# A change to a kernel

A Trainium2 kernel in Tile for eight cores. Each change is traced through the code before it is run; then its result is given, and at the end why.

## The inputs

From the reference program:

~~~python
kernel_name = 'mk_adaln_d1_jaxref_r8_e18a4b'
~~~

The reference program's inputs, by name, type and shape, before any split over the cores:

~~~text
L0_attn_x: bfloat16 [2, 1024, 256]
L0_attn_Wq: bfloat16 [256, 256]
L0_attn_Wk: bfloat16 [256, 256]
L0_attn_Wv: bfloat16 [256, 256]
L0_attn_Wg1: bfloat16 [256, 16]
L0_attn_Wg2: bfloat16 [16, 256]
L0_attn_bg2: bfloat16 [256]
L0_attn_Wgate: bfloat16 [256, 256]
L0_attn_norm_w: bfloat16 [16]
L0_attn_Wo: bfloat16 [256, 256]
L0_ffn_gate_w: bfloat16 [8, 256]
L0_ffn_expert_fc1: bfloat16 [8, 176, 256]
L0_ffn_expert_fc2: bfloat16 [8, 176, 256]
L0_ffn_expert_proj: bfloat16 [8, 256, 176]
L0_ffn_shared_fc1: bfloat16 [704, 256]
L0_ffn_shared_fc2: bfloat16 [704, 256]
L0_ffn_shared_proj: bfloat16 [256, 704]
L0_ffn_shared_gate_w: bfloat16 [1, 256]
L0_c: bfloat16 [2, 256]
L0_wmod: bfloat16 [256, 1536]
~~~

## The kernel

This version passes the check below. Parts that the changes do not touch are left out, as marked.

~~~python
import numpy as np
from concourse import bass, mybir
AF = mybir.ActivationFunctionType
ALU = mybir.AluOpType
AX = mybir.AxisListType
BF = mybir.dt.bfloat16
F32 = mybir.dt.float32
GROUPS = [list(range(8))]
EPS = 1e-5
C_ID = 0
C_U = 128
C_X0 = 256
C_X1 = 264
C_SU = 272
C_S1 = 400
C_BK = 528
C_RP = 656
C_CM = 784
C_ME = 848
C_N = 850
SEL_N = 17 * 128
def _tables():
# ... lines 23 to 49 left out
def input_shard_spec():
    e = ("core_a", "core_b", "hbm")
    return {
        "L0_attn_x": ("core_a", ("core_b", "hbm"), None),
        "L0_c": ("core_a", None),
        "L0_ffn_expert_fc1": (e, None, None),
        "L0_ffn_expert_fc2": (e, None, None),
        "L0_ffn_expert_proj": (e, None, None),
    }
def kernel(tc, ins, outs):
# ... lines 60 to 63 left out
    ctab_d = nc.inline_tensor(ctab.astype(ml_dtypes.bfloat16), name="ctab")
    sel_d = nc.inline_tensor(sel.astype(ml_dtypes.bfloat16), name="seltab")
    V, S, T, G = nc.vector, nc.scalar, nc.tensor, nc.gpsimd
    ET = mybir.EngineType
    with tc.sbuf_pool(name="sb", bufs=1) as sb, tc.psum_pool(name="ps", bufs=6) as pp, \
            tc.psum_pool(name="pso", bufs=1) as po, tc.sbuf_pool(name="wk", bufs=4) as wk, \
            tc.manual_schedule(engines={ET.PE, ET.Activation, ET.DVE, ET.Pool, ET.SP}):
        def ps(shape, name, dt=F32):
            return pp.tile(shape, dt, name=name, tag="ps")
        def sbt(shape, name, dt=BF):
            return sb.tile(shape, dt, name=name)
        mine = [sbt([128, 768], f"mine{i}") for i in range(2)]
        W = [sbt([128, 8, 768], f"W{i}") for i in range(2)]
        st = sbt([128, 66], "st", F32)
        ST = sbt([128, 8, 66], "ST", F32)
        yt = [sbt([128, 256], "y0"), sbt([128, 128], "y1a"), sbt([128, 128], "y1b")]
        YT = [sbt([128, 8, 256], f"Y{t}") for t in range(2)]
        with tc.collective(replica_groups=GROUPS, shared_outs=[W[0][:], W[1][:], ST[:], YT[0][:], YT[1][:]], sems=6) as cc:
            S.preload_act_table_set("natural_log_exp_and_others")
            D = nc.sync
# ... lines 84 to 97 left out
            bg2 = sbt([1, 256], "bg2")
            D.dma_start(out=bg2[:], in_=ins["L0_attn_bg2"][:].unsqueeze(0))
            def wload(key, name):
                t = sbt([128, 2, 256], name)
                D.dma_start(out=t[:], in_=ins[key].rearrange("(k p) n -> p k n", p=128))
                return t
            wk_ = wload("L0_attn_Wk", "wk_")
            fA = sbt([128, 2, 256], "fA")
            fB = sbt([128, 2, 256], "fB")
            pAB = sbt([128, 2, 256], "pAB")
            e1, e2 = ins["L0_ffn_expert_fc1"][0], ins["L0_ffn_expert_fc2"][0]
            D.dma_start(out=fA[:, 0, :], in_=e1[0:128, :])
            D.dma_start(out=fA[:, 1, :], in_=e2[0:128, :])
            D.dma_start(out=pAB[:, :, 0:176], in_=ins["L0_ffn_expert_proj"][0].rearrange("(k p) f -> p k f", p=128))
            wv = wload("L0_attn_Wv", "wv")
            D.dma_start(out=ct[:, 272:C_N], in_=ctab_d[:, 272:C_N])
            D.dma_start(out=wm[:, :, 512:1536], in_=wmd[:, :, 512:1536])
            wq = wload("L0_attn_Wq", "wq")
            wgate = wload("L0_attn_Wgate", "wgate")
            D.dma_start(out=fB[0:48, 0, :], in_=e1[128:176, :])
            D.dma_start(out=fB[0:48, 1, :], in_=e2[128:176, :])
            gw = sbt([9, 256], "gw")
            D.dma_start(out=gw[0:8, :], in_=ins["L0_ffn_gate_w"][:, :])
            D.dma_start(out=gw[8:9, :], in_=ins["L0_ffn_shared_gate_w"][:, :])
            nw = sbt([16, 1], "nw")
            D.dma_start(out=nw[:], in_=ins["L0_attn_norm_w"][:].unsqueeze(1))
            wo = wload("L0_attn_Wo", "wo")
# ... lines 125 to 156 left out
            PD = po.tile([128, 512], F32, name="PD", tag="O0")
            def dummy(n, N=512, to=None):
                to = ps([128, 512], "PE") if to is None else to
                for _ in range(n):
                    T.matmul(to[:, 0:N], dm[:, 0:128], dm[:, 0:N], start=True, stop=True)
            dummy(9, to=PD)
            bs = sbt([128, 2, 6], "bs", F32)
            mv = sbt([128, 2, 2], "mv", F32)
            ce = sbt([128, 2], "ce", F32)
            S.activation(ce[:], cT[:], AF.Exp, scale=-1.0)
            for t in range(2):
                V.bn_stats(out=bs[:, t, :], in_=x[:, t, :])
# ... lines 169 to 185 left out
            G.tensor_copy(out=idf[:], in_=idn)
            def modcol(b0, name):
                m = ps([128, 4], "pm")
                for j in range(4):
                    for k in range(2):
                        T.matmul(m[:, j:j + 1], wm[:, k, b0 + 128 * j:b0 + 128 * j + 128], sT[:, k:k + 1], start=(k == 0), stop=(k == 1))
                o = sbt([128, 4], name, F32)
                V.tensor_copy(out=o[:, 0:2], in_=m[:, 0:2])
                V.tensor_scalar(out=o[:, 2:4], in0=m[:, 2:4], scalar1=1.0, scalar2=None, op0=ALU.add)
                return o
            m1 = modcol(0, "m1")
            wgp = ps([16, 2, 128], "wgp", BF)
            for k in range(2):
                T.transpose(wgp[:, k, :], wg1[:, k, :], idn)
            wg1T = sbt([16, 2, 128], "wg1T")
            S.activation(wg1T[:], wgp[:], AF.Copy, scale=-1.0)
            xT = ps([128, 2, 256], "xT", BF)
            for t in range(2):
                for k in range(2):
                    T.transpose(xT[:, k, t * 128:t * 128 + 128], xn[:, t, k * 128:k * 128 + 128], idn)
            wgf = ps([128, 2, 256], "wgf")
            for k in range(2):
                T.matmul(wgf[:, k, :], wg1T[:, k, :], wg2[:], start=True, stop=True)
            Wg = sbt([128, 2, 256], "Wg")
            nz = [ps([128, 256], f"nz{t}") for t in range(2)]
            for t in range(2):
                T.matmul(nz[t][:], nrow[:], bg2[:], start=True, stop=False)
            dummy(1, to=PD)
            hT = sbt([128, 2, 256], "hT")
            V.tensor_scalar(out=hT[:, 0, :], in0=xT[:, 0, :], scalar1=m1[:, 2:3], scalar2=m1[:, 0:1], op0=ALU.mult, op1=ALU.add)
            S.activation(hT[:, 1, :], xT[:, 1, :], AF.Identity, scale=m1[:, 3:4], bias=m1[:, 1:2])
            V.tensor_copy(out=Wg[:, 0, :], in_=wgf[:, 0, :])
            S.copy(out=Wg[:, 1, :], in_=wgf[:, 1, :])
            for t in range(2):
                for k in range(2):
                    T.matmul(nz[t][:], hT[:, k, t * 128:t * 128 + 128], Wg[:, k, :], start=False, stop=(k == 1))
            uu = sbt([128, 2, 256], "uu", F32)
            sp = sbt([128, 2, 256], "sp")
            for t in range(2):
                V.tensor_scalar(out=uu[:, t, :], in0=nz[t][:], scalar1=40.0, scalar2=None, op0=ALU.min)
            for t in range(2):
                S.activation(uu[:, t, :], uu[:, t, :], AF.Exp)
                S.activation(uu[:, t, :], uu[:, t, :], AF.Ln, bias=1.0)
            kt = ps([128, 2, 256], "kt")
            for t in range(2):
                for k in range(2):
                    T.matmul(kt[:, t, :], hT[:, k, t * 128:t * 128 + 128], wk_[:, k, :], start=(k == 0), stop=(k == 1))
            tA = ps([128, 768], "tA", BF)
            for i in range(2):
                for k in range(2):
                    T.transpose(tA[:, (2 * i + k) * 128:(2 * i + k) * 128 + 128], fA[:, i, k * 128:k * 128 + 128], idn)
            for k in range(2):
                T.transpose(tA[:, 512 + 128 * k:640 + 128 * k], pAB[:, k, 0:128], idn)
            vp = ps([128, 2, 256], "vp")
            for t in range(2):
                for k in range(2):
                    T.matmul(vp[:, t, :], hT[:, k, t * 128:t * 128 + 128], wv[:, k, :], start=(k == 0), stop=(k == 1))
            V.tensor_copy(out=mine[0][:], in_=tA[:])
            for t in range(2):
                V.tensor_tensor(out=sp[:, t, :], in0=uu[:, t, :], in1=nz[t][:], op=ALU.max)
            vt = sbt([128, 2, 256], "vt")
            S.copy(out=vt[:], in_=vp[:])
            ga_s = sbt([128, 2, 256], "ga_s", F32)
            ga_a = sbt([128, 2, 256], "ga_a", F32)
            gax = sbt([128, 2, 256], "gax", F32)
            H = ps([128, 2, 256], "H")
            T.matmul(H[:, 0, :], ct[:, C_SU:C_SU + 128], sp[:, 0, :], start=True, stop=False)
            T.matmul(H[:, 0, :], ct[:, C_S1:C_S1 + 128], sp[:, 1, :], start=False, stop=True)
            T.matmul(H[:, 1, :], ct[:, C_SU:C_SU + 128], sp[:, 1, :], start=True, stop=True)
            Mp = ps([128, 66], "Mp")
            for k in range(2):
# ... lines 257 to 259 left out
            for k in range(2):
                for t in range(2):
                    T.matmul(gt[k][:, t * 128:t * 128 + 128], sp[:, t, k * 128:k * 128 + 128], ct[:, C_U:C_U + 128], start=True, stop=True)
                for t in range(2):
                    cx = C_X0 if t == 0 else C_X1
                    T.matmul(gt[k][:, 256:264], sp[:, t, k * 128:k * 128 + 128], ct[:, cx:cx + 8], start=(t == 0), stop=(t == 1))
            kT = ps([128, 2, 256], "kT")
            for m in range(2):
                for k in range(2):
                    T.matmul(kT[:, m, :], wk_[:, k, m * 128:m * 128 + 128], hT[:, k, :], start=(k == 0), stop=(k == 1))
            eH = sbt([128, 2, 256], "eH", F32)
            Ke = sbt([128, 2, 256], "Ke")
            for t in range(2):
                S.activation(eH[:, t, :], H[:, t, :], AF.Exp)
            for t in range(2):
                V.tensor_tensor(out=Ke[:, t, :], in0=kt[:, t, :], in1=eH[:, t, :], op=ALU.mult)
            S.activation(st[:, 64:66], Mp[:, 64:66], AF.Exp)
            for k in range(2):
                for t in range(2):
                    for r in range(4):
                        c0 = k * 128 + 32 * r
                        T.matmul(Mp[32 * r:32 * r + 32, 32 * k:32 * k + 32], Ke[:, t, c0:c0 + 32], vt[:, t, c0:c0 + 32], start=(t == 0), stop=(t == 1))
            for e in range(2):
                G.tensor_copy(out=Vz[:, e].rearrange("p t (h e v) -> p (t h) e v", e=2, v=16)[:, :, e, :],
                              in_=vt[:].rearrange("p t (h e v) -> p (t h) e v", e=2, v=16)[:, :, e, :])
            eG = sbt([128, 2, 264], "eG", F32)
            eN = sbt([128, 2, 256], "eN", F32)
            Kh = sbt([128, 2, 256], "Kh")
            Qh = sbt([128, 2, 256], "Qh")
            for k in range(2):
                S.activation(eN[:, k, :], gt[k][:, 0:256], AF.Exp, scale=-1.0)
            V.tensor_tensor(out=Kh[:, 0, :], in0=kT[:, 0, :], in1=eN[:, 0, :], op=ALU.mult)
            V.tensor_tensor(out=st[:, 0:64].rearrange("p (k e v) -> p k e v", k=2, e=2), in0=Mp[:, 0:64].rearrange("p (k e v) -> p k e v", k=2, e=2),
                            in1=me[:].unsqueeze(1).unsqueeze(3).to_broadcast([128, 2, 2, 16]), op=ALU.mult)
            incS = cc.remote_dma_broadcast_einops(ST[:], st[:], remote_sem=cc.sems[1], repeat="R p f -> S p R f")
            incA = cc.remote_dma_broadcast_einops(W[0][:], mine[0][:], remote_sem=cc.sems[0], repeat="R p f -> S p R f")
            V.tensor_tensor(out=Kh[:, 1, :], in0=kT[:, 1, :], in1=eN[:, 1, :], op=ALU.mult)
            qT = ps([128, 2, 256], "qT")
            for m in range(2):
                for k in range(2):
                    T.matmul(qT[:, m, :], wq[:, k, m * 128:m * 128 + 128], hT[:, k, :], start=(k == 0), stop=(k == 1))
            for k in range(2):
                S.activation(eG[:, k, :], gt[k][:], AF.Exp)
            kp = ps([128, 2, 256], "kp", BF)
            for k in range(2):
                for t in range(2):
                    T.transpose(kp[:, t, k * 128:k * 128 + 128], Kh[:, k, t * 128:t * 128 + 128], idn)
            for k in range(2):
                V.tensor_tensor(out=Qh[:, k, :], in0=qT[:, k, :], in1=eG[:, k, 0:256], op=ALU.mult)
            Kt = sbt([128, 2, 256], "Kt")
            S.copy(out=Kt[:], in_=kp[:])
            Qe = sbt([128, 2, 2, 256], "Qe")
            V.tensor_scalar(out=Qe[:, 0], in0=Qh[:], scalar1=me[:, 0:1], scalar2=None, op0=ALU.mult)
            V.tensor_scalar(out=Qe[:, 1], in0=Qh[:], scalar1=me[:, 1:2], scalar2=None, op0=ALU.mult)
            fq = sbt([128, 3, 2, 2], "fq", F32)
            G.tensor_tensor(out=fq[:], in0=eG[:, :, 256:259].rearrange("p k c -> p c k").unsqueeze(3).to_broadcast([128, 3, 2, 2]),
                            in1=me[:].unsqueeze(1).unsqueeze(1).to_broadcast([128, 3, 2, 2]), op=ALU.mult)
            gp = ps([128, 2, 256], "gp")
            for m in range(2):
                for k in range(2):
                    T.matmul(gp[:, m, :], wgate[:, k, m * 128:m * 128 + 128], hT[:, k, :], start=(k == 0), stop=(k == 1))
            ge = sbt([128, 2, 256], "ge", F32)
            gl = sbt([128, 2, 256], "gl", F32)
            S.copy(out=gl[:], in_=gp[:])
            S.activation(ge[:], gl[:], AF.Relu, bias=c40[:])
            S.activation(ge[:], ge[:], AF.Exp, scale=-1.0, bias=c40[:])
            tB = ps([128, 768], "tB", BF)
            for i in range(2):
                for k in range(2):
                    T.transpose(tB[:, (2 * i + k) * 128:(2 * i + k) * 128 + 128], fB[:, i, k * 128:k * 128 + 128], idn)
            for k in range(2):
                T.transpose(tB[:, 512 + 128 * k:640 + 128 * k], pAB[:, k, 128:256], idn)
            KV = [ps([128, 2, 2, 32], f"KV{cp}") for cp in range(2)]
            for t in range(2):
                for k in range(2):
                    for cp in range(2):
                        if t + cp == 2:
                            continue
                        P = slice(64 * cp, 64 * cp + 64)
# ... lines 339 to 347 left out
            AT = [ps([128, 2, 2, 2, 64], f"AT{r}") for r in range(4)]
            for t in range(2):
                for cp in range(2):
                    c0 = 128 * t + 64 * cp
                    for k in range(2):
                        for r in range(4):
                            T.matmul(AT[r][64 * cp:64 * cp + 64, t, k, :, :], Kh[32 * r:32 * r + 32, k, c0:c0 + 64],
                                     Qe[32 * r:32 * r + 32, :, k, c0:c0 + 64], start=True, stop=True)
            gab = ps([128, 2, 256], "gab")
            for i, b0 in enumerate((512, 1280)):
                for k in range(2):
                    T.matmul(gab[:, i, :], sTb[:, k, :], wm[:, k, b0:b0 + 256], start=(k == 0), stop=(k == 1))
            Sr = sbt([128, 3, 2, 32], "Sr")
            G.tensor_tensor(out=Sr[:].rearrange("p c k (e v) -> p (c k e) v", v=16), in0=Ts[:].rearrange("p c k (e v) -> p (c k e) v", v=16),
                            in1=fq[:].rearrange("p c k e -> p (c k e)").unsqueeze(2).to_broadcast([128, 12, 16]), op=ALU.mult)
            cm = ct[:, C_CM:C_CM + 64]
            Am = sbt([128, 4, 8, 64], "Am")
            Ae = sbt([128, 2, 8, 64], "Ae")
            cmb = cm.unsqueeze(1).to_broadcast([128, 8, 64])
            for r in (3, 2):
                S.copy(out=Ae[:, r - 2], in_=AT[r][:].rearrange("p t k e l -> p (t k e) l"))
            G.tensor_tensor(out=Am[:, 3], in0=Ae[:, 1], in1=cmb, op=ALU.mult)
            for r in (0, 1):
                V.tensor_tensor(out=Am[:, r], in0=AT[r][:].rearrange("p t k e l -> p (t k e) l"), in1=cmb, op=ALU.mult)
            V.tensor_tensor(out=Am[:, 2], in0=Ae[:, 0], in1=cmb, op=ALU.mult)
            S.copy(out=mine[1][:], in_=tB[:])
            incB = cc.remote_dma_broadcast_einops(W[1][:], mine[1][:], remote_sem=cc.sems[2], repeat="R p f -> S p R f")
            S.activation(ge[:], ge[:], AF.Ln, bias=1.0)
            S.activation(ge[:], ge[:], AF.Exp, scale=-1.0)
            S.activation(ga_a[:], gab[:], AF.Abs, scale=2.0)
            Qg = sbt([128, 2, 256], "Qg")
            for k in range(2):
                G.tensor_tensor(out=Qg[:, k, :].rearrange("p (c t l) -> p c t l", t=2, c=2), in0=Qh[:, k, :].rearrange("p (t c l) -> p c t l", t=2, c=2),
                                in1=eG[:, k, 260:264].rearrange("p (t c) -> p c t", t=2).unsqueeze(3).to_broadcast([128, 2, 2, 64]), op=ALU.mult)
            O = [po.tile([128, 2, 128], F32, name=f"O{t}", tag=f"O{t}") for t in range(2)]
            def av(r):
                for t in range(2):
                    for k in range(2):
                        for e in range(2):
                            for cp in range(2):
                                P = slice(64 * cp, 64 * cp + 64)
                                T.matmul(O[cp][32 * r:32 * r + 32, k, 64 * t:64 * t + 64], Vz[P, e, t, k * 128 + 32 * r:k * 128 + 32 * r + 32],
                                         Am[P, r, t * 4 + k * 2 + e, :], start=(t == 0 and k == 0 and e == 0), stop=False)
# ... lines 391 to 394 left out
            for c in range(1, 4):
                t, cp = c // 2, c % 2
                for k in range(2):
                    for r in range(4):
                        R = slice(32 * r, 32 * r + 32)
                        T.matmul(O[cp][R, k, 64 * t:64 * t + 64], Sr[R, c - 1, k, :], Qh[R, k, 128 * t + 64 * cp:128 * t + 64 * cp + 64], start=False, stop=False)
            wH = sbt([128, 256], "wH")
            wHp = sbt([64, 256], "wHp")
            tHH = ps([128, 2, 256], "tHH", BF)
            tH = tHH[:, 0, :].rearrange("p (a f) -> p a f", f=64)
            for i in range(2):
                for k in range(2):
                    T.transpose(tH[:, 2 * i + k, :], fH[:, i, k * 128:k * 128 + 128], idn[0:64, 0:64])
            for k in range(2):
                T.transpose(tHH[0:64, 1, 128 * k:128 * k + 128], pH[:, k, :], idn)
            nwp = ps([128, 1], "nwp")
            T.matmul(nwp[:], ct[0:16, C_RP:C_RP + 128], nw[:], start=True, stop=True)
            gwp = ps([128, 2, 16], "gwp", BF)
            for k in range(2):
                T.transpose(gwp[:, k, 0:9], gw[:, k * 128:k * 128 + 128], idn[0:9, 0:9])
            m2 = modcol(768, "m2")
            gwT = sbt([128, 2, 9], "gwT", F32)
            V.tensor_copy(out=gwT[:], in_=gwp[:, :, 0:9])
            gwm = sbt([128, 2, 9], "gwm", F32)
            V.tensor_tensor(out=gwm[:], in0=gwT[:], in1=m2[:, 2:4].unsqueeze(2).to_broadcast([128, 2, 9]), op=ALU.mult)
            nwf = sbt([128, 1], "nwf", F32)
            V.tensor_copy(out=nwf[:], in_=nwp[:])
            dummy(2)
            cc.wait_inc(cc.sems[1], incS, acquire=[ST[:]])
            V.tensor_copy(out=Tq[:, 1:4, :], in_=ST[:, bass.ds(base, 3), :])
            for j in (2, 3):
                for k in range(2):
                    V.scalar_tensor_tensor(out=Tq[:, j, 32 * k:32 * k + 32], in0=Tq[:, j - 1, 32 * k:32 * k + 32], scalar=Tq[:, j, 64 + k:65 + k],
                                           in1=Tq[:, j, 32 * k:32 * k + 32], op0=ALU.mult, op1=ALU.add)
            S0b = sbt([128, 2, 32], "S0b")
            V.tensor_copy(out=S0b[:].rearrange("p k f -> p (k f)").unsqueeze(1), in_=Tq[:, bass.ds(quart, 1), 0:64])
            for t in range(2):
                for k in range(2):
                    for r in range(4):
                        R = slice(32 * r, 32 * r + 32)
                        T.matmul(O[t][R, k, :], S0b[R, k, :], Qg[R, k, t * 128:t * 128 + 128], start=False, stop=(k == 1))
            S.copy(out=wH[:], in_=tHH[:, 0, :])
            gs = sbt([128, 2, 256], "gs")
            V.scalar_tensor_tensor(out=gs[:], in0=gl[:], scalar=nwf[:], in1=ge[:], op0=ALU.mult, op1=ALU.mult)
            V.tensor_scalar(out=ga_s[:], in0=gab[:], scalar1=0.0, scalar2=0.5, op0=ALU.is_ge, op1=ALU.subtract)
            V.scalar_tensor_tensor(out=gax[:], in0=ga_a[:], scalar=0.5, in1=ga_s[:], op0=ALU.max, op1=ALU.mult)
            wog = sbt([128, 2, 256], "wog")
            G.tensor_tensor(out=wog[:], in0=wo[:], in1=gax[:, 0:1, :].to_broadcast([128, 2, 256]), op=ALU.mult)
            V.tensor_tensor(out=wHp[:], in0=tHH[0:64, 1, :], in1=gax[0:64, 1, :], op=ALU.mult)
            cc.wait_inc(cc.sems[0], incA, acquire=[W[0][:]])
            cc.wait_inc(cc.sems[2], incB, acquire=[W[1][:]])
            for w in range(2):
                for r0 in (0, 4):
                    G.tensor_tensor(out=W[w][:, r0:r0 + 4, 512:768], in0=W[w][:, r0:r0 + 4, 512:768],
                                    in1=gax[:, 1:2, :].to_broadcast([128, 4, 256]), op=ALU.mult)
            sq = sbt([128, 2, 2, 128], "sq")
            rr = sbt([128, 2, 2, 128], "rr", F32)
# ... lines 452 to 464 left out
            for t in range(2):
                V.tensor_tensor(out=og0[:, t].rearrange("p k (u l) -> p k u l", u=2), in0=O[t][:].rearrange("p k (u l) -> p k u l", u=2),
                                in1=gs[:].rearrange("p k (u c l) -> p c k u l", u=2, c=2)[:, t], op=ALU.mult)
            ssl = []
            for t in range(2):
                ss = ps([128, 2, 128], "ss")
                ssl.append(ss)
                for k in range(2):
                    T.matmul(ss[:, k, :], ct[:, C_BK:C_BK + 128], sq[:, t, k, :], start=True, stop=True)
            for t in range(2):
                S.activation(rr[:, t], ssl[t][:], AF.Ln, bias=eps[:])
# ... lines 476 to 484 left out
            for t in range(2):
                V.tensor_tensor(out=og[:, t], in0=og0[:, t], in1=rb[:, t], op=ALU.mult)
                At = ps([128, 256], "At")
                Atl.append(At)
                for k in range(2):
                    T.matmul(At[:], og[:, t, k, :], wog[:, k, :], start=(k == 0), stop=(k == 1))
            dummy(6)
            b2 = sbt([128, 2, 6], "b2", F32)
            def rstd2(t):
                V.bn_aggr(out=mv2[:, t, :], in_=b2[:, t, :])
                S.activation(rs2[:, t:t + 1], mv2[:, t, 1:2], AF.Ln, bias=eps[:])
                S.activation(rs2[:, t:t + 1], rs2[:, t:t + 1], AF.Exp, scale=-0.5)
            V.tensor_tensor(out=x1[:, 0, :], in0=Atl[0][:], in1=xr[:, 0, :], op=ALU.add)
            V.bn_stats(out=b2[:, 0, :], in_=x1[:, 0, :])
# ... lines 499 to 504 left out
            def post3(t):
                V.tensor_scalar(out=xb[:, t, :], in0=x1[:, t, :], scalar1=mv2[:, t, 0:1], scalar2=rs2[:, t:t + 1], op0=ALU.subtract, op1=ALU.mult)
            def post4(t):
                hp = ps([128, 2, 128], "hp", BF)
                for k in range(2):
                    T.transpose(hp[:, k, :], xb[:, t, k * 128:k * 128 + 128], idn)
                for k in range(2):
                    V.tensor_scalar(out=h2[:, k, t * 128:t * 128 + 128], in0=hp[:, k, :], scalar1=m2[:, 2 + k:3 + k], scalar2=m2[:, k:k + 1], op0=ALU.mult, op1=ALU.add)
            lg = []
            def router_mm():
                l = ps([128, 2, 16], "lg")
                lg.append(l)
                for t in range(2):
                    for k in range(2):
                        T.matmul(l[:, t, 0:9], x1T[:, t, k, :], gwc[:, k, :], start=(k == 0), stop=(k == 1))
            def router_T(t):
                hf = ps([128, 2, 128], "hf")
                for k in range(2):
                    T.transpose(hf[:, k, :], x1[:, t, k * 128:k * 128 + 128], idf[:])
                if t == 0:
                    S.copy(out=x1T[:, t], in_=hf[:])
                else:
                    V.tensor_copy(out=x1T[:, t], in_=hf[:])
            combT = sbt([9, 2, 128], "combT")
            def w2(n, name, dt=F32):
                return sbt([128, 2, n], name, dt)
            l9, m8, dd, th, tsg, den, ex, sm, mk = (w2(n, nm) for n, nm in ((9, "l9"), (8, "m8"), (8, "dd"), (8, "th"), (1, "tsg"), (8, "den"), (8, "ex"), (1, "sm"), (8, "mk")))
            cb = w2(9, "cb", BF)
            def router_a():
                V.tensor_tensor(out=l9[:], in0=lg[0][:, :, 0:9], in1=rs2[:].unsqueeze(2).to_broadcast([128, 2, 9]), op=ALU.mult)
                V.tensor_tensor(out=l9[:], in0=l9[:], in1=krow[:].unsqueeze(1).to_broadcast([128, 2, 9]), op=ALU.add)
                for t in range(2):
                    V.max(out=m8[:, t, :], in_=l9[:, t, 0:8])
                V.tensor_tensor(out=dd[:], in0=l9[:, :, 0:8], in1=m8[:, :, 0:1].to_broadcast([128, 2, 8]), op=ALU.subtract)
                S.activation(th[:], dd[:], AF.Tanh, scale=0.5)
                S.activation(tsg[:], l9[:, :, 8:9], AF.Tanh, scale=0.5)
            def router_b():
                V.tensor_scalar(out=den[:], in0=th[:], scalar1=-1.0, scalar2=1.0, op0=ALU.mult, op1=ALU.add)
                V.reciprocal(out=den[:], in_=den[:])
                V.scalar_tensor_tensor(out=ex[:], in0=th[:], scalar=1.0, in1=den[:], op0=ALU.add, op1=ALU.mult)
                V.tensor_reduce(out=sm[:], in_=ex[:], op=ALU.add, axis=AX.X)
                V.reciprocal(out=sm[:], in_=sm[:])
                V.tensor_tensor(out=mk[:], in0=l9[:, :, 0:8], in1=m8[:, :, 1:2].to_broadcast([128, 2, 8]), op=ALU.is_ge)
                V.tensor_tensor(out=mk[:], in0=mk[:], in1=ex[:], op=ALU.mult)
                V.tensor_tensor(out=cb[:, :, 0:8], in0=mk[:], in1=sm[:].to_broadcast([128, 2, 8]), op=ALU.mult)
                V.tensor_scalar(out=cb[:, :, 8:9], in0=tsg[:], scalar1=0.5, scalar2=0.5, op0=ALU.mult, op1=ALU.add)
            def router_c():
                ctp = ps([9, 2, 128], "ctp", BF)
                for t in range(2):
                    T.transpose(ctp[:, t, :], cb[:, t, :], idn)
                V.tensor_copy(out=combT[:], in_=ctp[:])
            MO = {}
            GR = [(0, 0), (0, 4), (1, 0), (1, 4)]
            def up(t, g, us):
                w, r0 = GR[g]
                hh = [ps([128, 4, 128], f"h{i}") for i in range(2)]
                for i in range(2):
                    for j in range(4):
                        for k in range(2):
                            T.matmul(hh[i][:, j, :], W[w][:, r0 + j, (2 * i + k) * 128:(2 * i + k) * 128 + 128], h2[:, k, t * 128:t * 128 + 128],
                                     start=(k == 0), stop=(k == 1))
                s = wk.tile([128, 4, 128], BF, name="s", tag="s")
                S.activation(s[:], hh[0][:], AF.Silu)
                us.append((s, hh[1]))
            def u_mul(t, g, us):
                s, h = us[g]
                u = sbt([128, 4, 128], f"u{t}{g}")
                V.tensor_tensor(out=u[:], in0=s[:], in1=h[:], op=ALU.mult)
                us[g] = u
            def uph(t, us):
                h1 = ps([64, 2, 128], "h1h")
                for i in range(2):
                    for k in range(2):
                        T.matmul(h1[:, i, :], wH[:, (2 * i + k) * 64:(2 * i + k) * 64 + 64], h2[:, k, t * 128:t * 128 + 128], start=(k == 0), stop=(k == 1))
                s = wk.tile([64, 128], BF, name="sh", tag="sh")
                S.activation(s[:], h1[:, 0, :], AF.Silu)
                u = sbt([64, 128], f"uh{t}")
                V.tensor_tensor(out=u[:], in0=s[:], in1=h1[:, 1, :], op=ALU.mult)
                us.append(u)
            def comb(t, g, us):
                w, r0 = GR[g]
                cp_ = ps([128, 4, 128], "cbp")
                for j in range(4):
                    q = 8 * w + r0 + j
                    T.matmul(cp_[:, j, :], sel_s[:, q * 128:q * 128 + 128], combT[:, t, :], start=True, stop=True)
                cs = wk.tile([128, 4, 128], BF, name="cs", tag="cs")
                S.copy(out=cs[:], in_=cp_[:])
                V.tensor_tensor(out=us[g][:], in0=us[g][:], in1=cs[:], op=ALU.mult)
            def combh(t, us):
                cp_ = ps([64, 128], "cbh")
                T.matmul(cp_[:], sel_s[:, 16 * 128:16 * 128 + 64], combT[:, t, :], start=True, stop=True)
                V.tensor_tensor(out=us[4][:], in0=us[4][:], in1=cp_[:], op=ALU.mult)
            def down(t, g, us, first=False, last=False, cols=slice(0, 256)):
                if first and t not in MO:
                    MO[t] = po.tile([128, 256], F32, name=f"MO{t}", tag=f"O{t}")
                d = slice(512 + cols.start, 512 + cols.stop)
                if g == 4:
                    T.matmul(MO[t][:, cols], us[4][:], wHp[:, cols], start=first, stop=last)
                    return
                w, r0 = GR[g]
                for j in range(4):
                    T.matmul(MO[t][:, cols], us[g][:, j, :], W[w][:, r0 + j, d], start=(first and j == 0), stop=(last and j == 3))
            od = out.rearrange("b t c -> (b t) c").rearrange("(r t u l) c -> t u l r c", t=2, u=2, l=64)
            def store(u, cols):
                for t, eng in ((0, nc.sync), (1, S)):
                    eng.dma_start(out=od[t, u, :, :, cols], in_=YT[u][64 * t:64 * t + 64, :, cols])
            incY = [0, 0]
            def fin(i, t, cols):
                y = yt[i]
                V.tensor_tensor(out=y[:], in0=MO[t][:, cols], in1=x1[:, t, cols], op=ALU.add)
                incY[t] += 0
                iy = cc.remote_dma_broadcast_einops(YT[t][:, :, cols], y[:], remote_sem=cc.sems[3 + i], repeat="R p f -> S p R f")
                return iy
# ... lines 618 to 628 left out
            router_mm()
            u_mul(0, 2, u0)
            router_a()
            up(0, 3, u0)
            u_mul(0, 3, u0)
            uph(0, u0)
            router_b()
            up(1, 0, u1)
            u_mul(1, 0, u1)
            router_c()
            comb(0, 0, u0)
            comb(0, 1, u0)
            up(1, 1, u1)
            u_mul(1, 1, u1)
            comb(0, 2, u0)
            comb(0, 3, u0)
            combh(0, u0)
            up(1, 2, u1)
            u_mul(1, 2, u1)
            down(0, 0, u0, first=True)
            down(0, 1, u0)
            down(0, 2, u0)
            down(0, 3, u0)
            down(0, 4, u0, last=True)
            A = slice(0, 256)
            i0 = fin(0, 0, A)
            up(1, 3, u1)
            u_mul(1, 3, u1)
            comb(1, 0, u1)
            comb(1, 1, u1)
            uph(1, u1)
            comb(1, 2, u1)
            comb(1, 3, u1)
            combh(1, u1)
            cc.wait_inc(cc.sems[3], i0, acquire=[YT[0][:]])
            store(0, slice(0, 256))
            ii = []
            for i, cols in ((1, slice(0, 128)), (2, slice(128, 256))):
                down(1, 0, u1, first=True, cols=cols)
                for g in range(1, 5):
                    down(1, g, u1, last=(g == 4), cols=cols)
                ii.append(fin(i, 1, cols))
            for i, cols in ((0, slice(0, 128)), (1, slice(128, 256))):
                cc.wait_inc(cc.sems[4 + i], ii[i], acquire=[YT[1][:, :, cols]])
                store(1, cols)
~~~

## The check

Each version is built for the chip and then run in the instruction-level simulator with its race detector on. The run must end, and the outputs must be finite and agree with the reference within bounds. A version can fail by a data race, a semaphore race, a deadlock, NaN or inf, wrong values, a read of memory that it has not written, or a refusal by the build. The simulator fills memory that was never written with NaN and refuses most reads of bytes that still belong to an earlier tile. Tile gives a tile its slot at its first write; tiles of one tag take their slots in the order in which the code first writes them, while other ready work may be reordered; a deadlock over slots is found when the kernel is built.

## Change 1, to the kernel above

~~~diff
--- before.py
+++ after.py
@@ -102,6 +102,11 @@
                 D.dma_start(out=t[:], in_=ins[key].rearrange("(k p) n -> p k n", p=128))
                 return t
             wk_ = wload("L0_attn_Wk", "wk_")
+            wv = wload("L0_attn_Wv", "wv")
+            D.dma_start(out=ct[:, 272:C_N], in_=ctab_d[:, 272:C_N])
+            D.dma_start(out=wm[:, :, 512:1536], in_=wmd[:, :, 512:1536])
+            wq = wload("L0_attn_Wq", "wq")
+            wgate = wload("L0_attn_Wgate", "wgate")
             fA = sbt([128, 2, 256], "fA")
             fB = sbt([128, 2, 256], "fB")
             pAB = sbt([128, 2, 256], "pAB")
@@ -109,11 +114,6 @@
             D.dma_start(out=fA[:, 0, :], in_=e1[0:128, :])
             D.dma_start(out=fA[:, 1, :], in_=e2[0:128, :])
             D.dma_start(out=pAB[:, :, 0:176], in_=ins["L0_ffn_expert_proj"][0].rearrange("(k p) f -> p k f", p=128))
-            wv = wload("L0_attn_Wv", "wv")
-            D.dma_start(out=ct[:, 272:C_N], in_=ctab_d[:, 272:C_N])
-            D.dma_start(out=wm[:, :, 512:1536], in_=wmd[:, :, 512:1536])
-            wq = wload("L0_attn_Wq", "wq")
-            wgate = wload("L0_attn_Wgate", "wgate")
             D.dma_start(out=fB[0:48, 0, :], in_=e1[128:176, :])
             D.dma_start(out=fB[0:48, 1, :], in_=e2[128:176, :])
             gw = sbt([9, 256], "gw")
@@ -159,7 +159,7 @@
                 to = ps([128, 512], "PE") if to is None else to
                 for _ in range(n):
                     T.matmul(to[:, 0:N], dm[:, 0:128], dm[:, 0:N], start=True, stop=True)
-            dummy(9, to=PD)
+            dummy(8, to=PD)
             bs = sbt([128, 2, 6], "bs", F32)
             mv = sbt([128, 2, 2], "mv", F32)
             ce = sbt([128, 2], "ce", F32)
@@ -193,20 +193,21 @@
                 V.tensor_copy(out=o[:, 0:2], in_=m[:, 0:2])
                 V.tensor_scalar(out=o[:, 2:4], in0=m[:, 2:4], scalar1=1.0, scalar2=None, op0=ALU.add)
                 return o
-            m1 = modcol(0, "m1")
             wgp = ps([16, 2, 128], "wgp", BF)
             for k in range(2):
                 T.transpose(wgp[:, k, :], wg1[:, k, :], idn)
             wg1T = sbt([16, 2, 128], "wg1T")
             S.activation(wg1T[:], wgp[:], AF.Copy, scale=-1.0)
-            xT = ps([128, 2, 256], "xT", BF)
-            for t in range(2):
-                for k in range(2):
-                    T.transpose(xT[:, k, t * 128:t * 128 + 128], xn[:, t, k * 128:k * 128 + 128], idn)
+            m1 = modcol(0, "m1")
             wgf = ps([128, 2, 256], "wgf")
             for k in range(2):
                 T.matmul(wgf[:, k, :], wg1T[:, k, :], wg2[:], start=True, stop=True)
             Wg = sbt([128, 2, 256], "Wg")
+            S.copy(out=Wg[:], in_=wgf[:])
+            xT = ps([128, 2, 256], "xT", BF)
+            for t in range(2):
+                for k in range(2):
+                    T.transpose(xT[:, k, t * 128:t * 128 + 128], xn[:, t, k * 128:k * 128 + 128], idn)
             nz = [ps([128, 256], f"nz{t}") for t in range(2)]
             for t in range(2):
                 T.matmul(nz[t][:], nrow[:], bg2[:], start=True, stop=False)
@@ -214,8 +215,6 @@
             hT = sbt([128, 2, 256], "hT")
             V.tensor_scalar(out=hT[:, 0, :], in0=xT[:, 0, :], scalar1=m1[:, 2:3], scalar2=m1[:, 0:1], op0=ALU.mult, op1=ALU.add)
             S.activation(hT[:, 1, :], xT[:, 1, :], AF.Identity, scale=m1[:, 3:4], bias=m1[:, 1:2])
-            V.tensor_copy(out=Wg[:, 0, :], in_=wgf[:, 0, :])
-            S.copy(out=Wg[:, 1, :], in_=wgf[:, 1, :])
             for t in range(2):
                 for k in range(2):
                     T.matmul(nz[t][:], hT[:, k, t * 128:t * 128 + 128], Wg[:, k, :], start=False, stop=(k == 1))
@@ -230,24 +229,24 @@
             for t in range(2):
                 for k in range(2):
                     T.matmul(kt[:, t, :], hT[:, k, t * 128:t * 128 + 128], wk_[:, k, :], start=(k == 0), stop=(k == 1))
-            tA = ps([128, 768], "tA", BF)
-            for i in range(2):
-                for k in range(2):
-                    T.transpose(tA[:, (2 * i + k) * 128:(2 * i + k) * 128 + 128], fA[:, i, k * 128:k * 128 + 128], idn)
-            for k in range(2):
-                T.transpose(tA[:, 512 + 128 * k:640 + 128 * k], pAB[:, k, 0:128], idn)
             vp = ps([128, 2, 256], "vp")
             for t in range(2):
                 for k in range(2):
                     T.matmul(vp[:, t, :], hT[:, k, t * 128:t * 128 + 128], wv[:, k, :], start=(k == 0), stop=(k == 1))
-            V.tensor_copy(out=mine[0][:], in_=tA[:])
+            gm0 = ps([128, 256], "gm0")
+            for k in range(2):
+                T.matmul(gm0[:], sTb[:, k, :], wm[:, k, 512:512 + 256], start=(k == 0), stop=(k == 1))
+            dummy(1, to=PD)
             for t in range(2):
                 V.tensor_tensor(out=sp[:, t, :], in0=uu[:, t, :], in1=nz[t][:], op=ALU.max)
+            ga_s = sbt([128, 2, 256], "ga_s", F32)
+            ga_a = sbt([128, 2, 256], "ga_a", F32)
+            gab2 = sbt([128, 2, 256], "gab2", F32)
+            gax = sbt([128, 2, 256], "gax", F32)
+            S.copy(out=gab2[:, 0, :], in_=gm0[:])
+            S.activation(ga_a[:, 0, :], gm0[:], AF.Abs, scale=2.0)
             vt = sbt([128, 2, 256], "vt")
             S.copy(out=vt[:], in_=vp[:])
-            ga_s = sbt([128, 2, 256], "ga_s", F32)
-            ga_a = sbt([128, 2, 256], "ga_a", F32)
-            gax = sbt([128, 2, 256], "gax", F32)
             H = ps([128, 2, 256], "H")
             T.matmul(H[:, 0, :], ct[:, C_SU:C_SU + 128], sp[:, 0, :], start=True, stop=False)
             T.matmul(H[:, 0, :], ct[:, C_S1:C_S1 + 128], sp[:, 1, :], start=False, stop=True)
@@ -267,6 +266,12 @@
             for m in range(2):
                 for k in range(2):
                     T.matmul(kT[:, m, :], wk_[:, k, m * 128:m * 128 + 128], hT[:, k, :], start=(k == 0), stop=(k == 1))
+            tA = ps([128, 768], "tA", BF)
+            for i in range(2):
+                for k in range(2):
+                    T.transpose(tA[:, (2 * i + k) * 128:(2 * i + k) * 128 + 128], fA[:, i, k * 128:k * 128 + 128], idn)
+            for k in range(2):
+                T.transpose(tA[:, 512 + 128 * k:640 + 128 * k], pAB[:, k, 0:128], idn)
             eH = sbt([128, 2, 256], "eH", F32)
             Ke = sbt([128, 2, 256], "Ke")
             for t in range(2):
@@ -279,9 +284,8 @@
                     for r in range(4):
                         c0 = k * 128 + 32 * r
                         T.matmul(Mp[32 * r:32 * r + 32, 32 * k:32 * k + 32], Ke[:, t, c0:c0 + 32], vt[:, t, c0:c0 + 32], start=(t == 0), stop=(t == 1))
-            for e in range(2):
-                G.tensor_copy(out=Vz[:, e].rearrange("p t (h e v) -> p (t h) e v", e=2, v=16)[:, :, e, :],
-                              in_=vt[:].rearrange("p t (h e v) -> p (t h) e v", e=2, v=16)[:, :, e, :])
+            G.tensor_scalar(out=ga_s[:, 0, :], in0=gab2[:, 0, :], scalar1=0.0, scalar2=0.5, op0=ALU.is_ge, op1=ALU.subtract)
+            G.tensor_scalar(out=ga_a[:, 0, :], in0=ga_a[:, 0, :], scalar1=0.5, scalar2=None, op0=ALU.max)
             eG = sbt([128, 2, 264], "eG", F32)
             eN = sbt([128, 2, 256], "eN", F32)
             Kh = sbt([128, 2, 256], "Kh")
@@ -292,37 +296,48 @@
             V.tensor_tensor(out=st[:, 0:64].rearrange("p (k e v) -> p k e v", k=2, e=2), in0=Mp[:, 0:64].rearrange("p (k e v) -> p k e v", k=2, e=2),
                             in1=me[:].unsqueeze(1).unsqueeze(3).to_broadcast([128, 2, 2, 16]), op=ALU.mult)
             incS = cc.remote_dma_broadcast_einops(ST[:], st[:], remote_sem=cc.sems[1], repeat="R p f -> S p R f")
-            incA = cc.remote_dma_broadcast_einops(W[0][:], mine[0][:], remote_sem=cc.sems[0], repeat="R p f -> S p R f")
             V.tensor_tensor(out=Kh[:, 1, :], in0=kT[:, 1, :], in1=eN[:, 1, :], op=ALU.mult)
+            gp = ps([128, 2, 256], "gp")
+            for m in range(2):
+                for k in range(2):
+                    T.matmul(gp[:, m, :], wgate[:, k, m * 128:m * 128 + 128], hT[:, k, :], start=(k == 0), stop=(k == 1))
             qT = ps([128, 2, 256], "qT")
             for m in range(2):
                 for k in range(2):
                     T.matmul(qT[:, m, :], wq[:, k, m * 128:m * 128 + 128], hT[:, k, :], start=(k == 0), stop=(k == 1))
             for k in range(2):
                 S.activation(eG[:, k, :], gt[k][:], AF.Exp)
+            S.copy(out=mine[0][:], in_=tA[:])
+            incA = cc.remote_dma_broadcast_einops(W[0][:], mine[0][:], remote_sem=cc.sems[0], repeat="R p f -> S p R f")
             kp = ps([128, 2, 256], "kp", BF)
             for k in range(2):
                 for t in range(2):
                     T.transpose(kp[:, t, k * 128:k * 128 + 128], Kh[:, k, t * 128:t * 128 + 128], idn)
             for k in range(2):
                 V.tensor_tensor(out=Qh[:, k, :], in0=qT[:, k, :], in1=eG[:, k, 0:256], op=ALU.mult)
+            ge = sbt([128, 2, 256], "ge", F32)
+            gl = sbt([128, 2, 256], "gl", F32)
+            S.copy(out=gl[:], in_=gp[:])
             Kt = sbt([128, 2, 256], "Kt")
             S.copy(out=Kt[:], in_=kp[:])
+            S.activation(ge[:], gl[:], AF.Relu, bias=c40[:])
+            S.activation(ge[:], ge[:], AF.Exp, scale=-1.0, bias=c40[:])
             Qe = sbt([128, 2, 2, 256], "Qe")
             V.tensor_scalar(out=Qe[:, 0], in0=Qh[:], scalar1=me[:, 0:1], scalar2=None, op0=ALU.mult)
             V.tensor_scalar(out=Qe[:, 1], in0=Qh[:], scalar1=me[:, 1:2], scalar2=None, op0=ALU.mult)
             fq = sbt([128, 3, 2, 2], "fq", F32)
             G.tensor_tensor(out=fq[:], in0=eG[:, :, 256:259].rearrange("p k c -> p c k").unsqueeze(3).to_broadcast([128, 3, 2, 2]),
                             in1=me[:].unsqueeze(1).unsqueeze(1).to_broadcast([128, 3, 2, 2]), op=ALU.mult)
-            gp = ps([128, 2, 256], "gp")
-            for m in range(2):
-                for k in range(2):
-                    T.matmul(gp[:, m, :], wgate[:, k, m * 128:m * 128 + 128], hT[:, k, :], start=(k == 0), stop=(k == 1))
-            ge = sbt([128, 2, 256], "ge", F32)
-            gl = sbt([128, 2, 256], "gl", F32)
-            S.copy(out=gl[:], in_=gp[:])
-            S.activation(ge[:], gl[:], AF.Relu, bias=c40[:])
-            S.activation(ge[:], ge[:], AF.Exp, scale=-1.0, bias=c40[:])
+            for e in range(2):
+                G.tensor_copy(out=Vz[:, e].rearrange("p t (h e v) -> p (t h) e v", e=2, v=16)[:, :, e, :],
+                              in_=vt[:].rearrange("p t (h e v) -> p (t h) e v", e=2, v=16)[:, :, e, :])
+            G.tensor_tensor(out=gax[:, 0, :], in0=ga_a[:, 0, :], in1=ga_s[:, 0, :], op=ALU.mult)
+            Qg = sbt([128, 2, 256], "Qg")
+            for k in range(2):
+                G.tensor_tensor(out=Qg[:, k, :].rearrange("p (c t l) -> p c t l", t=2, c=2), in0=Qh[:, k, :].rearrange("p (t c l) -> p c t l", t=2, c=2),
+                                in1=eG[:, k, 260:264].rearrange("p (t c) -> p c t", t=2).unsqueeze(3).to_broadcast([128, 2, 2, 64]), op=ALU.mult)
+            wog = sbt([128, 2, 256], "wog")
+            G.tensor_tensor(out=wog[:], in0=wo[:], in1=gax[:, 0:1, :].to_broadcast([128, 2, 256]), op=ALU.mult)
             tB = ps([128, 768], "tB", BF)
             for i in range(2):
                 for k in range(2):
@@ -353,10 +368,15 @@
                         for r in range(4):
                             T.matmul(AT[r][64 * cp:64 * cp + 64, t, k, :, :], Kh[32 * r:32 * r + 32, k, c0:c0 + 64],
                                      Qe[32 * r:32 * r + 32, :, k, c0:c0 + 64], start=True, stop=True)
-            gab = ps([128, 2, 256], "gab")
-            for i, b0 in enumerate((512, 1280)):
-                for k in range(2):
-                    T.matmul(gab[:, i, :], sTb[:, k, :], wm[:, k, b0:b0 + 256], start=(k == 0), stop=(k == 1))
+            nwp = ps([128, 1], "nwp")
+            T.matmul(nwp[:], ct[0:16, C_RP:C_RP + 128], nw[:], start=True, stop=True)
+            gwp = ps([128, 2, 16], "gwp", BF)
+            for k in range(2):
+                T.transpose(gwp[:, k, 0:9], gw[:, k * 128:k * 128 + 128], idn[0:9, 0:9])
+            gm1 = ps([128, 256], "gm1")
+            for k in range(2):
+                T.matmul(gm1[:], sTb[:, k, :], wm[:, k, 1280:1280 + 256], start=(k == 0), stop=(k == 1))
+            dummy(2)
             Sr = sbt([128, 3, 2, 32], "Sr")
             G.tensor_tensor(out=Sr[:].rearrange("p c k (e v) -> p (c k e) v", v=16), in0=Ts[:].rearrange("p c k (e v) -> p (c k e) v", v=16),
                             in1=fq[:].rearrange("p c k e -> p (c k e)").unsqueeze(2).to_broadcast([128, 12, 16]), op=ALU.mult)
@@ -371,14 +391,11 @@
                 V.tensor_tensor(out=Am[:, r], in0=AT[r][:].rearrange("p t k e l -> p (t k e) l"), in1=cmb, op=ALU.mult)
             V.tensor_tensor(out=Am[:, 2], in0=Ae[:, 0], in1=cmb, op=ALU.mult)
             S.copy(out=mine[1][:], in_=tB[:])
+            S.copy(out=gab2[:, 1, :], in_=gm1[:])
+            S.activation(ga_a[:, 1, :], gm1[:], AF.Abs, scale=2.0)
             incB = cc.remote_dma_broadcast_einops(W[1][:], mine[1][:], remote_sem=cc.sems[2], repeat="R p f -> S p R f")
             S.activation(ge[:], ge[:], AF.Ln, bias=1.0)
             S.activation(ge[:], ge[:], AF.Exp, scale=-1.0)
-            S.activation(ga_a[:], gab[:], AF.Abs, scale=2.0)
-            Qg = sbt([128, 2, 256], "Qg")
-            for k in range(2):
-                G.tensor_tensor(out=Qg[:, k, :].rearrange("p (c t l) -> p c t l", t=2, c=2), in0=Qh[:, k, :].rearrange("p (t c l) -> p c t l", t=2, c=2),
-                                in1=eG[:, k, 260:264].rearrange("p (t c) -> p c t", t=2).unsqueeze(3).to_broadcast([128, 2, 2, 64]), op=ALU.mult)
             O = [po.tile([128, 2, 128], F32, name=f"O{t}", tag=f"O{t}") for t in range(2)]
             def av(r):
                 for t in range(2):
@@ -398,29 +415,9 @@
                     for r in range(4):
                         R = slice(32 * r, 32 * r + 32)
                         T.matmul(O[cp][R, k, 64 * t:64 * t + 64], Sr[R, c - 1, k, :], Qh[R, k, 128 * t + 64 * cp:128 * t + 64 * cp + 64], start=False, stop=False)
-            wH = sbt([128, 256], "wH")
-            wHp = sbt([64, 256], "wHp")
-            tHH = ps([128, 2, 256], "tHH", BF)
-            tH = tHH[:, 0, :].rearrange("p (a f) -> p a f", f=64)
-            for i in range(2):
-                for k in range(2):
-                    T.transpose(tH[:, 2 * i + k, :], fH[:, i, k * 128:k * 128 + 128], idn[0:64, 0:64])
-            for k in range(2):
-                T.transpose(tHH[0:64, 1, 128 * k:128 * k + 128], pH[:, k, :], idn)
-            nwp = ps([128, 1], "nwp")
-            T.matmul(nwp[:], ct[0:16, C_RP:C_RP + 128], nw[:], start=True, stop=True)
-            gwp = ps([128, 2, 16], "gwp", BF)
-            for k in range(2):
-                T.transpose(gwp[:, k, 0:9], gw[:, k * 128:k * 128 + 128], idn[0:9, 0:9])
-            m2 = modcol(768, "m2")
-            gwT = sbt([128, 2, 9], "gwT", F32)
-            V.tensor_copy(out=gwT[:], in_=gwp[:, :, 0:9])
-            gwm = sbt([128, 2, 9], "gwm", F32)
-            V.tensor_tensor(out=gwm[:], in0=gwT[:], in1=m2[:, 2:4].unsqueeze(2).to_broadcast([128, 2, 9]), op=ALU.mult)
+            cc.wait_inc(cc.sems[1], incS, acquire=[ST[:]])
             nwf = sbt([128, 1], "nwf", F32)
             V.tensor_copy(out=nwf[:], in_=nwp[:])
-            dummy(2)
-            cc.wait_inc(cc.sems[1], incS, acquire=[ST[:]])
             V.tensor_copy(out=Tq[:, 1:4, :], in_=ST[:, bass.ds(base, 3), :])
             for j in (2, 3):
                 for k in range(2):
@@ -433,16 +430,13 @@
                     for r in range(4):
                         R = slice(32 * r, 32 * r + 32)
                         T.matmul(O[t][R, k, :], S0b[R, k, :], Qg[R, k, t * 128:t * 128 + 128], start=False, stop=(k == 1))
-            S.copy(out=wH[:], in_=tHH[:, 0, :])
             gs = sbt([128, 2, 256], "gs")
             V.scalar_tensor_tensor(out=gs[:], in0=gl[:], scalar=nwf[:], in1=ge[:], op0=ALU.mult, op1=ALU.mult)
-            V.tensor_scalar(out=ga_s[:], in0=gab[:], scalar1=0.0, scalar2=0.5, op0=ALU.is_ge, op1=ALU.subtract)
-            V.scalar_tensor_tensor(out=gax[:], in0=ga_a[:], scalar=0.5, in1=ga_s[:], op0=ALU.max, op1=ALU.mult)
-            wog = sbt([128, 2, 256], "wog")
-            G.tensor_tensor(out=wog[:], in0=wo[:], in1=gax[:, 0:1, :].to_broadcast([128, 2, 256]), op=ALU.mult)
-            V.tensor_tensor(out=wHp[:], in0=tHH[0:64, 1, :], in1=gax[0:64, 1, :], op=ALU.mult)
             cc.wait_inc(cc.sems[0], incA, acquire=[W[0][:]])
             cc.wait_inc(cc.sems[2], incB, acquire=[W[1][:]])
+            G.tensor_scalar(out=ga_s[:, 1, :], in0=gab2[:, 1, :], scalar1=0.0, scalar2=0.5, op0=ALU.is_ge, op1=ALU.subtract)
+            G.tensor_scalar(out=ga_a[:, 1, :], in0=ga_a[:, 1, :], scalar1=0.5, scalar2=None, op0=ALU.max)
+            G.tensor_tensor(out=gax[:, 1, :], in0=ga_a[:, 1, :], in1=ga_s[:, 1, :], op=ALU.mult)
             for w in range(2):
                 for r0 in (0, 4):
                     G.tensor_tensor(out=W[w][:, r0:r0 + 4, 512:768], in0=W[w][:, r0:r0 + 4, 512:768],
@@ -465,6 +459,11 @@
             for t in range(2):
                 V.tensor_tensor(out=og0[:, t].rearrange("p k (u l) -> p k u l", u=2), in0=O[t][:].rearrange("p k (u l) -> p k u l", u=2),
                                 in1=gs[:].rearrange("p k (u c l) -> p c k u l", u=2, c=2)[:, t], op=ALU.mult)
+            m2 = modcol(768, "m2")
+            gwT = sbt([128, 2, 9], "gwT", F32)
+            V.tensor_copy(out=gwT[:], in_=gwp[:, :, 0:9])
+            gwm = sbt([128, 2, 9], "gwm", F32)
+            V.tensor_tensor(out=gwm[:], in0=gwT[:], in1=m2[:, 2:4].unsqueeze(2).to_broadcast([128, 2, 9]), op=ALU.mult)
             ssl = []
             for t in range(2):
                 ss = ps([128, 2, 128], "ss")
@@ -488,7 +487,17 @@
                 Atl.append(At)
                 for k in range(2):
                     T.matmul(At[:], og[:, t, k, :], wog[:, k, :], start=(k == 0), stop=(k == 1))
-            dummy(6)
+            wH = sbt([128, 256], "wH")
+            wHp = sbt([64, 256], "wHp")
+            tHH = ps([128, 2, 256], "tHH", BF)
+            tH = tHH[:, 0, :].rearrange("p (a f) -> p a f", f=64)
+            for i in range(2):
+                for k in range(2):
+                    T.transpose(tH[:, 2 * i + k, :], fH[:, i, k * 128:k * 128 + 128], idn[0:64, 0:64])
+            for k in range(2):
+                T.transpose(tHH[0:64, 1, 128 * k:128 * k + 128], pH[:, k, :], idn)
+            S.copy(out=wH[:], in_=tHH[:, 0, :])
+            dummy(4)
             b2 = sbt([128, 2, 6], "b2", F32)
             def rstd2(t):
                 V.bn_aggr(out=mv2[:, t, :], in_=b2[:, t, :])
@@ -632,34 +641,35 @@
             up(0, 3, u0)
             u_mul(0, 3, u0)
             uph(0, u0)
+            up(1, 0, u1)
             router_b()
-            up(1, 0, u1)
             u_mul(1, 0, u1)
-            router_c()
-            comb(0, 0, u0)
-            comb(0, 1, u0)
             up(1, 1, u1)
             u_mul(1, 1, u1)
+            up(1, 2, u1)
+            router_c()
+            u_mul(1, 2, u1)
+            V.tensor_tensor(out=wHp[:], in0=tHH[0:64, 1, :], in1=gax[0:64, 1, :], op=ALU.mult)
+            comb(0, 0, u0)
+            up(1, 3, u1)
+            comb(0, 1, u0)
+            u_mul(1, 3, u1)
+            uph(1, u1)
             comb(0, 2, u0)
             comb(0, 3, u0)
             combh(0, u0)
-            up(1, 2, u1)
-            u_mul(1, 2, u1)
             down(0, 0, u0, first=True)
+            comb(1, 0, u1)
             down(0, 1, u0)
+            comb(1, 1, u1)
             down(0, 2, u0)
+            comb(1, 2, u1)
             down(0, 3, u0)
             down(0, 4, u0, last=True)
+            comb(1, 3, u1)
+            combh(1, u1)
             A = slice(0, 256)
             i0 = fin(0, 0, A)
-            up(1, 3, u1)
-            u_mul(1, 3, u1)
-            comb(1, 0, u1)
-            comb(1, 1, u1)
-            uph(1, u1)
-            comb(1, 2, u1)
-            comb(1, 3, u1)
-            combh(1, u1)
             cc.wait_inc(cc.sems[3], i0, acquire=[YT[0][:]])
             store(0, slice(0, 256))
             ii = []
@@ -668,6 +678,6 @@
                 for g in range(1, 5):
                     down(1, g, u1, last=(g == 4), cols=cols)
                 ii.append(fin(i, 1, cols))
-            for i, cols in ((0, slice(0, 128)), (1, slice(128, 256))):
-                cc.wait_inc(cc.sems[4 + i], ii[i], acquire=[YT[1][:, :, cols]])
-                store(1, cols)
+            for i in range(2):
+                cc.wait_inc(cc.sems[4 + i], ii[i], acquire=[YT[1][:]])
+            store(1, slice(0, 256))
~~~

### Trace

1. Hunks in the diff's order.
 - Loads: `wv`, the `ct` tail, the `wm` tail, `wq` and `wgate` move ahead of `fA`/`pAB`.
 - Warm-up: `dummy(9, to=PD)` becomes 8, bank of tag O0.
 - `m1` goes after `wg1T`; `Wg` becomes one `S.copy`; `xT` goes after it.
 - `tA` moves behind `kT`; new `gm0` (tag ps), `gab2`, and one PD dummy.
 - G gets `tensor_scalar` on `ga_s[:, 0]`, `ga_a[:, 0]`; the `Vz` copies move down.
 - `gp` moves before `qT`; the `mine[0]` copy goes to S and `incA` after it; `gl`, `ge`, `Qg`, `wog`, `gax[:, 0]` move up.
 - `gab` is replaced by `gm1`; `nwp`, `gwp` and `dummy(2)` come before `Sr`.
 - The `sems[1]` wait comes ahead of `nwf`; `gax[:, 1]` is made on G.
 - `m2`, `gwT`, `gwm` go after `og0`; `tHH`, `wH` go after `At`; dummy 6 becomes 4.
 - The tail is reordered; `wHp` is written after `u_mul(1, 2, u1)`.
 - Two waits acquire all of `YT[1]`, then one store.

2. Loads. Is `wm` columns 512 to 767 loaded before `gm0`? The load `wm[:, :, 512:1536]` stands earlier in the code, and Tile adds the wait. `ct` from 272 on feeds H as before. `sTb` and `c40` are created in omitted lines, so the place of `sTb` cannot be read; no printed line contradicts it. `c40` is only read earlier across printed lines, with no omission between its new and old places.

3. Front of PSUM, six slots of tag ps. At `H` the held tiles are nz0, nz1, kt, vp, gm0, with H the sixth; xT is done because hT exists. H's matmuls need `sp`, whose V ops are the last readers of nz0 and nz1, so Mp and gt0 take those. gt1 and kT follow once S has read gm0 (`gab2`, `ga_a`) and vp (`vt`); neither needs later PE work. This part has no cycle.

4. Next, tA. Held: kt, H, Mp, gt0, gt1, kT, which is six. Does tA's first transpose wait on something behind it on PE? `S.activation(eH...)` reads H and needs only H's matmuls, so H's slot comes free. gp takes kt's slot after `Ke`. qT can take the slot of Mp or kT: V runs `Kh[:, 0]`, the `st` product and `Kh[:, 1]`, all fed by PE work ahead of gp. kp can take the second of those slots or a gt slot after `eG`. S then reads tA into `mine[0]` and gp into `gl`. Each release precedes the need.

5. `gm0` arithmetic. Formerly `gax = max(2|g|, 0.5) * ((g >= 0) - 0.5)`. Now S writes `gab2` and `ga_a` with scale 2.0, G applies `max` 0.5, then `is_ge` minus 0.5, then the product. Halves 0 and 1 use wm 512 and 1280 as `gab` did. G sees only SBUF operands, which respects the Trainium skill's rule on PSUM that GpSimd cannot touch it. These chained G ops keep the same partitions, hence the same Q7 core.

6. Middle of PSUM. tB plus AT0 to AT3 are five after KV is released; KV's readers are in omitted lines. nwp is the sixth. gwp waits for a slot: S's `Ae` copy of AT[3] frees one, and gm1 can take AT[2]'s. In that case the `dummy(2)` tile finds tB, AT0, AT1, nwp, gwp, gm1 held. V's `Am[:, 0]` frees AT0 and needs only finished matmuls and `cmb`. S frees tB and gm1 afterwards. nwp stays until `nwf`, which follows the `sems[1]` wait; incS was issued long before on every core. That closes.

7. `gwp` survives until `gwT`, after `og0`; five slots remain for ss, pm and the like. Do omitted lines 452 to 464 read `m2` or `gwm`? That cannot be seen; the printed readers of `m2` (the `gwm` product and `post4`) come later.

8. `tHH` is now long-lived: written after At, last read by `V.tensor_tensor(out=wHp[:]...)`, behind `u_mul(1, 2)`. Could PE run out of slots before that? From `router_mm`: tHH, hh[1] of (0,2) and lg make three; `up(0, 3)` makes five at most. V frees by `u_mul(0, 2)`, `router_a`, `u_mul(0, 3)`. `uph(0)` adds one; `up(1, 0)`, `up(1, 1)`, `up(1, 2)` each add two. Before `up(1, 2)` at most tHH plus four hh tiles remain once uph is read, and Silu and `u_mul(1, 0)` free two. ctp then needs one: tHH, two of (1,1), two of (1,2) are five. V runs router_b, `u_mul(1, 0)`, `u_mul(1, 1)`, the `combT` copy, `u_mul(1, 2)`, `wHp`; none waits for a PE tile behind a blocked one. The omitted calls before `router_mm` have one slot fewer than before; that part cannot be counted.

9. SBUF wk tags. `s` has four slots: Silu of (1,2) needs (0,2) to have been multiplied, and V does that early. Silu of (1,3) needs `u_mul(0, 3)`. `cs` slots are freed by V multiplications in the same order as S copies. This stays within four.

10. List indices. `uph(0, u0)` follows `up(0, 3)`, so `us[4]` is the shared part; `uph(1, u1)` follows `up(1, 3)`, likewise index 4. `u_mul` precedes `comb` for every g. `wH` is written before `uph(0)`, and `wHp` before `down(0, 4)`. Interleaved `comb(1, g)` uses other banks than MO[0], so its start flags leave MO's bits alone.

11. PD and O0. The extra PD dummies precede `O[0]`'s first write, so tag O0 passes from PD to O[0] to MO[0] in order.

12. Semaphores. `incA` still uses sems[0], incS 1, incB 2, and the fins 3, 4, 5; one transfer stream per semaphore. `mine[0]` has one writer, S, ahead of incA.

13. The store. Does the first wait's `acquire=[YT[1][:]]` expose columns 128 to 255 too soon? No read sits between the waits; `store(1, slice(0, 256))` comes after both loop trips, and the second acquire covers the whole tile. Both remote sends are issued before either wait. Each half is therefore covered by its own count.

14. G's W scaling. `gax[:, 1, :]` is written on G directly ahead of the `W[w]` products, after waits on sems 0 and 2; `gab2[:, 1]` comes from S well before. `wHp` on V reads one PSUM tensor and one SBUF tensor, both starting at partition 0, which is legal.

15. Forecast. No certain fault appears. The riskiest new access is tHH's hold across the expert loops, closed by the slot count of step 8 for the printed part; next is the wider acquire, closed by the store standing after both waits. Remaining doubt lies in omitted uses of `sTb`, `m2` and `gwm`. The version is expected to pass.

Verdict before the run: it passes the check (chance of passing: 79 in 100).

### Result

The version passed the check.

## Why change 1 passed

A near version read memory that it had not written, or went out of bounds:

~~~text
concourse.bass_interp.WorkerFailure: Worker process crashed during simulation: 1 (exit code 1), 4 (exit code 1), 7 (exit code 1)
Worker 1 raised RuntimeError: Attempt to read data for sbuf tensor mine0_108 (id: 6) accessed memory that's uninitialized
(The other workers' errors are in this exception's `raised`, and on stderr.)
~~~

From that version to this one:

~~~diff
--- before.py
+++ after.py
@@ -297,5 +297,4 @@
                             in1=me[:].unsqueeze(1).unsqueeze(3).to_broadcast([128, 2, 2, 16]), op=ALU.mult)
             incS = cc.remote_dma_broadcast_einops(ST[:], st[:], remote_sem=cc.sems[1], repeat="R p f -> S p R f")
-            incA = cc.remote_dma_broadcast_einops(W[0][:], mine[0][:], remote_sem=cc.sems[0], repeat="R p f -> S p R f")
             V.tensor_tensor(out=Kh[:, 1, :], in0=kT[:, 1, :], in1=eN[:, 1, :], op=ALU.mult)
             gp = ps([128, 2, 256], "gp")
@@ -310,4 +309,5 @@
                 S.activation(eG[:, k, :], gt[k][:], AF.Exp)
             S.copy(out=mine[0][:], in_=tA[:])
+            incA = cc.remote_dma_broadcast_einops(W[0][:], mine[0][:], remote_sem=cc.sems[0], repeat="R p f -> S p R f")
             kp = ps([128, 2, 256], "kp", BF)
             for k in range(2):
~~~

The easiest place to break was the send of `mine[0]`. The change takes the copy of `tA` away from its old place after `vp` and writes it as `S.copy(out=mine[0][:], in_=tA[:])`, behind the `eG` activations. In the passing version `incA = cc.remote_dma_broadcast_einops(W[0][:], mine[0][:], ...)` stands directly after that copy.

The near version kept `incA` at its old place, right after `incS`, so the send was traced before any line had written `mine[0]`. Tile derives the read-after-write dependence from the accesses traced before the read; a later copy can only be ordered after the send. The send therefore read bytes with no writer, and the message names that buffer: "sbuf tensor mine0_108 ... accessed memory that's uninitialized". The two versions differ only in the place of the `incA` line.

In the kernel before the change `V.tensor_copy(out=mine[0][:], in_=tA[:])` stood well ahead of `incA`, which protected the old place. The rule comes from the code and Tile's dependency tracking; the message confirms which buffer.

The merged store is safe as well: both `cc.wait_inc` lines for `YT[1]` precede `store(1, slice(0, 256))`. They hold no engine; the store's reads of the acquired tile wait for the counts.

On a chip. No chip run of this version is shown, and a pass in the simulator leaves that open.

The trace in hindsight. The forecast was right. Step 12 decided it: "`mine[0]` has one writer, S, ahead of `incA`"; step 15 nevertheless named the hold of `tHH` as the riskiest access.

Step 3's six held tiles, nz0, nz1, kt, vp, gm0 and H, recount right.

Step 5 is false in one detail, the order on G: the code applies `is_ge` minus 0.5 to `gab2` first and `max` 0.5 to `ga_a` second. The two operations touch different tiles, so the product is the same.

Step 6's slot count recounts right: tB, four AT and nwp are six, so gwp, the seventh, does wait. Its appeal to `incS` for the release of nwp is mistaken, though: `nwf` follows the `sems[1]` wait only in the code. That line holds no engine and `nwf` does not read `ST`, so nwp is freed without any peer's send.

Neither slip touches the verdict. Steps 2, 7 and 8 leaned on left-out lines (`sTb`, readers of `m2` and `gwm`, the calls before `router_mm`); the pass settles these doubts for the simulator's build.

To carry over. When a change moves the copy that fills a send buffer, check that the `remote_dma_broadcast_einops` reading it still stands after the copy in the code, since Tile orders a read only behind writes traced before it.
